# A change to a kernel

A Trainium2 kernel in raw Bass. Each change is traced through the code before it is run; then its result is given, and at the end why.

## The inputs

The reference program's inputs, by name, type and shape:

~~~text
x: float32 [16, 128, 256]
ctx_2048: float32 [16, 128, 256]
mask_BxSxS2_ff0: float32 [16, 128, 128]
g_xattn: float32 [4]
g_ffn: float32 [4]
L0_xattn_Wq: float32 [512, 256]
L0_xattn_Wk: float32 [256, 64]
L0_xattn_Wv: float32 [256, 64]
L0_xattn_Wsk: float32 [256, 64]
L0_xattn_Wsv: float32 [256, 64]
L0_xattn_Wo: float32 [256, 256]
L0_ffn_router_w: float32 [8, 256]
L0_ffn_w1: float32 [8, 256, 128]
L0_ffn_w2: float32 [8, 256, 128]
L0_ffn_w3: float32 [8, 128, 256]
L1_xattn_gamma: float32 []
L1_ffn_gate_w: float32 [8, 256]
L1_ffn_expert_w: float32 [8, 256, 256]
L1_ffn_expert_b: float32 [8, 256]
L2_xattn_wq: float32 [256, 256]
L2_xattn_bq: float32 [256]
L2_xattn_wk: float32 [256, 256]
L2_xattn_bk: float32 [256]
L2_xattn_wv: float32 [256, 256]
L2_xattn_bv: float32 [256]
L2_xattn_wo: float32 [256, 256]
L2_xattn_bo: float32 [256]
L2_ffn_factors: float32 [8, 256, 256]
L2_ffn_bias: float32 [256]
L3_ffn_w12: float32 [8, 256, 256]
L3_ffn_w3: float32 [8, 256, 128]
L3_ffn_router_w: float32 [8, 256]
L3_ffn_expert_bias: float32 [8]
L3_ffn_sw1: float32 [1024, 256]
L3_ffn_sw2: float32 [1024, 256]
L3_ffn_sw3: float32 [256, 1024]
~~~

## The kernel

This version passes the check below. Parts that the changes do not touch are left out, as marked.

~~~python
import numpy as np
from contextlib import ExitStack
import concourse.bass as bass
from concourse import mybir
F32 = mybir.dt.float32
BF16 = mybir.dt.bfloat16
F32R = mybir.dt.float32r
U32 = mybir.dt.uint32
ALU = mybir.AluOpType
ACT = mybir.ActivationFunctionType
AX = mybir.AxisListType
NB = 16
T = 128
C = 256
# ... lines 15 to 35 left out
    def __init__(self, sem, per, credit=0, base=0):
        self.sem, self.per, self.credit = sem, per, base + credit
        self.given = credit
    def at(self, item, k):
        return item * self.per + (k + self.credit)
def bass_program(nc, a, out, n_stages=8):
    ctx = ExitStack()
    with ctx:
        def sb(name, shape, dt=F32):
            return ctx.enter_context(nc.sbuf_tensor(name, shape, dt))
        def sem(name):
            return ctx.enter_context(nc.semaphore(name))
# ... lines 48 to 50 left out
        def bank(n, k=1):
            return psum[:, 512 * n:512 * (n + k)]
        x = sb("x", [128, NB, C])
        ident = sb("ident", [128, 128])
        identb = sb("identb", [128, 128], BF16)
        gates = sb("gates", [128, 9])
        loaded_x = [sem("loaded_x0"), sem("loaded_x1")]
        loaded_later = sem("loaded_later")
        loaded_c = sem("loaded_c")
        gates_ready = sem("gates_ready")
        x_done = Flag(sem("x_done"), 1)
        stats = sb("stats", [128, 4, 6])
        mv = sb("mv", [128, 4, 2])
        veps = sb("veps", [128, 4, 1])
        rstd = sb("rstd", [128, 4, 1])
        minus_half = sb("minus_half", [128, 1])
        xn = sb("xn", [128, 2, 2, C])
# ... lines 68 to 76 left out
        ext0 = sb("ext0", [128, 6144], BF16)
# ... lines 78 to 83 left out
        PT = sb("PT", [128, 12 * 512])
# ... lines 85 to 96 left out
        rden = sb("rden", [128, 512])
        bc_sb = sb("bc_sb", [128, 512])
# ... lines 99 to 124 left out
        dl = sb("dl", [128, 2, 1])
        th = sb("th", [128, 2, 8])
        wk = sb("wk", [128, 2, 2])
        den = sb("den", [128, 2, 1])
        oh = sb("oh", [128, 2, 2, TOP_E])
# ... lines 130 to 136 stand in the diff
        v_raw = sb("v_raw", [128, 2, 2 * 128])
# ... lines 138 to 145 stand in the diff
        gg = sb("gg", [128, 1])
        cnat = sb("cnat", [128, 2, C])
# ... lines 148 to 164 left out
        q_tmp = sb("q_tmp", [128, C])
# ... lines 166 to 181 left out
        def over(at, name, shape, dt=F32):
# ... lines 183 to 194 left out
        hTf = over(rden_at, "hTf", [128, 4, 2 * T])
        parts_at = here()
# ... lines 197 to 203 stand in the diff
        eb_split = Flag(sem("eb_split"), 5, 1)
        factors = PT[:, 2048:6144]
        fsum_ready = sem("fsum_ready")
        escr = nc.dram_tensor("escr", (3, TOP_E * C), BF16, kind="Internal").ap()
        kscr = nc.dram_tensor("kscr", (NB, 3, 128, C), BF16, kind="Internal").ap()
        qscr = nc.dram_tensor("qscr", (2, 3, 128, C), BF16, kind="Internal").ap()
# ... lines 210 to 215 left out
        def stage_flags(s, names, n_items=NB):
            for n, per, credit in names:
                count = NB // 2 if n[-1] in "01" else NB if (n, per, credit) in LN else n_items
                if (n, credit) not in shared:
                    shared[n, credit] = [sem(n + (f"_{credit}" if credit else "")), 0]
                entry = shared[n, credit]
                f[s, n] = Flag(entry[0], per, credit, entry[1])
                entry[1] += per * count
        given = set()
        def give(eng, keys):
            for key in keys:
                fl = f.get(key)
                if fl and fl.given and (key[1], fl.given) not in given:
                    given.add((key[1], fl.given))
                    eng.sem_inc(fl.sem, fl.given)
        LN = [("stats", 1, 0), ("mv", 1, 0), ("veps", 1, 0), ("rstd", 1, 0), ("xn", 1, 0)]
# ... lines 232 to 238 left out
        def ff_flags(s):
# ... lines 240 to 250 left out
            if s in (1, 7):
# ... lines 252 to 261 stand in the diff
                             ("mxT_psum", 1, 0), ("mxT", 1, 0), ("st", 1, 0), ("p", 2, 2), ("pv", 1, 0), ("pvc", 1, 0), ("pvT", 1, 0), ("rden", 1, 0), ("on", 1, 0),
                             ("oquant", 6, 0), ("oT_psum", 1, 0), ("oT", 1, 0), ("y", 1, 0), ("fin", 2, 0)])
        ff_flags(5)
        stage_flags(6, LN + [("w7_raw0", 16, 0), ("w7_raw1", 16, 0), ("w7_high", 1, 0), ("w7_low", 1, 0), ("ctx_loaded0", 16, 0), ("ctx_loaded1", 16, 0), ("rows_loaded0", 16, 0), ("rows_loaded1", 16, 0), ("s_psum", 1, 0), ("s", 1, 0), ("y", 1, 0)])
        ff_flags(7)
        ends[0] = (x_done.sem, NB)
# ... lines 268 to 270 left out
        for n, s in enumerate((2, 4, 6)):
            ends[s] = (x_done.sem, NB * (n + 2))
        block = ctx.enter_context(nc.Block())
        def plain(eng):
            eng.sem_inc(waited, 1)
# ... lines 276 to 286 left out
        def ln_stats(s, dve, b, slot, i4):
            F = lambda n: f[s, n]
            nc.vector.bn_stats(stats[:, i4], x[:, b]).then_inc(F("stats").sem, 1)
            dve.wait_ge(F("stats").sem, F("stats").at(b, 1))
            plain(dve)
            nc.vector.bn_aggr(mv[:, i4], stats[:, i4]).then_inc(F("mv").sem, 1)
        def ln_apply(s, dve, b, i4, out_):
            F = lambda n: f[s, n]
            dve.wait_ge(F("rstd").sem, F("rstd").at(b, 1))
            nc.vector.tensor_scalar(out_, x[:, b], mv[:, i4, 0:1], rstd[:, i4], ALU.subtract, ALU.mult).then_inc(F("xn").sem, 1)
        def rstd_step(st, pool):
            F = lambda n: f[st, n]
            def rs(b, s):
                pool.wait_ge(F("mv").sem, F("mv").at(b, 1))
                plain(pool)
                nc.gpsimd.tensor_scalar(veps[:, s], mv[:, s, 1:2], EPS_LN, None, ALU.add).then_inc(F("veps").sem, 1)
                pool.wait_ge(F("veps").sem, F("veps").at(b, 1))
                nc.gpsimd.tensor_tensor(rstd[:, s], veps[:, s], minus_half[:], ALU.pow).then_inc(F("rstd").sem, 1)
            return rs
        def pool_stage(st, pool):
            rs = rstd_step(st, pool)
# ... lines 308 to 311 left out
        def split3(V, eng, src, dst, res, fl, item, k0=0):
# ... lines 313 to 323 left out
        def pipeline(eng, first, body, last, ahead=1, n_items=NB):
            first()
            body(None, 0, ahead, 0, ahead // 2, 0)
            loops = (n_items - 1 - ahead) // 2
# ... lines 328 to 344 left out
        def s0_dve(dve):
            F = lambda n: f[0, n]
            V = nc.vector
            def wait(n, b, k):
                dve.wait_ge(F(n).sem, F(n).at(b, k))
# ... lines 350 to 365 left out
            def normalise(p):
                wait("pvT", p, 1)
                pv = bank(2).rearrange("p (m w) -> p m w", w=32)
                V.reciprocal(rden[:, 0:32].rearrange("p (m u) -> p m u", u=2), pv[:, :, 16:18]).then_inc(F("rden").sem, 1)
                wait("rden", p, 1)
                V.tensor_tensor(o_n[:].rearrange("p q h -> p (q h)").rearrange("p (m u d) -> p m u d", u=2, d=D0),
                                pv[:, :, 0:16].rearrange("p m (u d) -> p m u d", u=2),
                                rden[:, 0:32].rearrange("p (m u) -> p m u", u=2).unsqueeze(3).to_broadcast([128, 16, 2, D0]), ALU.mult).then_inc(F("on").sem, 1)
# ... lines 374 to 376 left out
            def maxima(b, k):
                fill = SCORE_FILLS[k]
                w, m, u0 = QUERY_WINDOWS[fill[0][0]][1], len(fill), 4 * fill[0][0] + fill[0][1]
                wait("sq", b, k + 1)
                src = bank(4, 2).rearrange("p (e c) -> p e c", e=2)[:, :, 0:m * w].rearrange("p e (j w) -> p e j w", w=w)
                V.tensor_reduce(mx0[:, u0:u0 + m].rearrange("p j e -> p e j"), src, axis=AX.X, op=ALU.max, negate=True).then_inc(F("mx").sem, 1)
# ... lines 383 to 386 left out
            def body(i, s, half_i):
                pp, b, n, m = i - 2, i, i + 1, i + 2
# ... lines 389 to 416 left out
                    V.tensor_copy(mxq0[:].rearrange("p b q -> p (b q)"), bank(4).bitcast(BF16)[:, 0:512]).then_inc(F("mxT").sem, 1)
# ... lines 418 to 421 left out
            def wait(n, b, k):
                act.wait_ge(F(n).sem, F(n).at(b, k))
# ... lines 424 to 462 left out
            def wait(n, b, k):
                pe.wait_ge(F(n).sem, F(n).at(b, k))
# ... lines 465 to 510 left out
                t.then_inc(F("sq").sem, 1)
# ... lines 512 to 528 left out
                t.then_inc(F("st").sem, 1)
# ... lines 530 to 596 left out
                    values(p, 1 - s, VALUE_TILES[2:6]).then_inc(F("pv").sem, 1)
# ... lines 598 to 604 left out
                    t.then_inc(F("mxT_psum").sem, 1)
# ... lines 606 to 612 left out
            def wait(n, b, k):
                pool.wait_ge(F(n).sem, F(n).at(b, k))
                plain(pool)
# ... lines 616 to 645 left out
            def body(i, s, half_i):
                b, n, m = i, i + 1, i + 2
                if among(m):
                    rs(m, s)
                if among(n):
                    k_split(n, 1 - s)
                if among(b):
                    place_values(b, s)
                    context(b, s, half_i)
# ... lines 655 to 659 left out
        def quant(dve, src, dst, sc, tmp, fl, item, k0, amax_done=False):
# ... lines 661 to 719 left out
                nc.vector.bn_aggr(mv[:, 2 * s + u], stats[:, 2 * s + u]).then_inc(F("mv").sem, 1)
# ... lines 721 to 725 left out
            pe.wait_ge(F("xn").sem, F("xn").at(2 * p + 1, 1))
# ... lines 727 to 852 left out
            def first():
                ff_front_pe(st, pe, 0, 0)
                router_pe(st, pe, 0, 0)
# ... lines 856 to 885 left out
            def first():
                if st == 1:
                    act.wait_ge(w_loaded[1], 16)
                    split_weights(0)
                    split_weights(1)
                ff_front_act(st, act, 0, 0)
                router_act(st, act, 0)
# ... lines 893 to 909 left out
        def glu_dve(st, dve):
# ... lines 911 to 925 left out
            def add(b, s, i):
                acc = F("acc")
                dve.wait_ge(F("y").sem, F("y").at(b, i + 1))
                if i > 0:
                    dve.wait_ge(acc.sem, acc.at(b, i))
                for u in range(2):
                    t = V.scalar_tensor_tensor(x[:, 2 * b + u], bank(4 + i % 2)[:, C * u:C * (u + 1)], cw[:, s, u, i:i + 1], x[:, 2 * b + u], ALU.mult, ALU.add)
                t.then_inc(acc.sem, 1)
            def first():
                ff_front_dve(st, dve, 0, 0)
                if st == 1:
                    split_weights(0)
                low_x(st, dve, 0, 0)
                if st == 1:
                    split_weights(1)
                for k in range(ROUTE_STEPS[st]):
                    router_step(st, dve, 0, 0, k)
# ... lines 943 to 984 left out
        def s3_pe(pe):
            F = lambda n: f[3, n]
            MM = nc.tensor.matmul
            def first():
                ff_front_pe(3, pe, 0, 0)
                router_pe(3, pe, 0, 0)
# ... lines 991 to 1012 left out
        def s3_act(act):
# ... lines 1014 to 1016 left out
            def first():
                for j in range(4):
                    if j == 1:
                        front(0, 0)
                    nc.scalar.copy(w3h[:, :, 512 * j:512 * (j + 1)], w3e[:, :, 512 * j:512 * (j + 1)]).then_inc(w3_high, 1)
            pipeline(act, first, lambda p, b, n, s, turn, turn_b: front(n, 1 - s) if n is not None else None, lambda p, s: None, n_items=NB // 2)
        def s3_dve(dve):
# ... lines 1024 to 1028 left out
            def first():
                ff_front_dve(3, dve, 0, 0)
                split_weights(0)
                low_x(3, dve, 0, 0)
                for k in range(ROUTE_STEPS[3]):
                    router_step(3, dve, 0, 0, k)
                for j in range(1, 4):
                    split_weights(j)
            def body(p, b, n, s, turn, turn_b):
# ... lines 1038 to 1041 left out
                for j in range(4):
                    dve.wait_ge(F("y").sem, F("y").at(b, j + 1))
                    for e in range(2):
                        for u in range(2):
# ... lines 1046 to 1048 left out
                            nc.vector.scalar_tensor_tensor(x[:, 2 * b + u], bank(2 + 2 * (j % 2) + u)[:, C * e:C * (e + 1)], cw[:, s, u, 2 * j + e:2 * j + e + 1],
                                                           x[:, 2 * b + u], ALU.mult, ALU.add).then_inc(acc.sem, 1)
# ... lines 1051 to 1061 left out
            def body(p, b, n, s, turn, turn_b):
                pe.wait_ge(F("xnT").sem, F("xnT").at(b, 1))
                if n is not None:
                    ff_front_pe(5, pe, n, 1 - s)
                pe.wait_ge(F("acc").sem, F("acc").at(b, -1))
                for u in range(2):
                    for c in range(NC):
                        t = nc.tensor.matmul(bank(2 + s)[:, C * u:C * (u + 1)], xnT[:, s, c, T * u:T * (u + 1)], fsum[:, c], start=(c == 0), stop=(c == NC - 1))
                t.then_inc(F("y").sem, 1)
# ... lines 1071 to 1075 left out
        def s5_dve(dve):
            F = lambda n: f[5, n]
            V = nc.vector
            def first():
                ff_front_dve(5, dve, 0, 0)
                ff_front_dve(5, dve, 1, 1)
            def body(p, b, n, s, turn, turn_b):
                xs = x[:, bass.ds(2 * b, 2)]
                V.tensor_tensor(xs, xs, fb[:].unsqueeze(1).to_broadcast([128, 2, C]), ALU.add).then_inc(F("bias").sem, 1)
# ... lines 1085 to 1087 left out
                dve.wait_ge(F("bias").sem, F("bias").at(b, 1))
                dve.wait_ge(F("y").sem, F("y").at(b, 1))
# ... lines 1090 to 1137 stand in the diff
            P.memset(tail[:, 0:816], 0.0).then_inc(v2_ready, 1)
# ... lines 1139 to 1264 stand in the diff
                sp.dma_start(ctxT[:, s], a["ctxT"][:, b]).then_inc(F(f"ctx_loaded{s}").sem, 16)
                sp.dma_start(msk[:, s, 0], a["mask"][:, b]).then_inc(F(f"msk_loaded{s}").sem, 16)
# ... lines 1267 to 1269 left out
            with sp.Fori(0, NB // 2 - 1) as i:
# ... lines 1271 to 1275 left out
        def s4_pool(pool):
            F = lambda n: f[4, n]
            P = nc.gpsimd
            rs = rstd_step(4, pool)
            def split(b, s, turn, wait=True):
                pool.wait_ge(F(f"msk_loaded{s}").sem, F(f"msk_loaded{s}").at(turn, 32))
                plain(pool)
                if wait:
                    pool.wait_ge(F("st").sem, F("st").at(b, -1))
                    plain(pool)
                P.tensor_copy(mskp[:, s, :, 0], msk[:, s]).then_inc(F("msk").sem, 1)
                pool.wait_ge(F("msk").sem, F("msk").at(b, 1))
                P.tensor_tensor(mskp[:, s, :, 1], msk[:, s], mskp[:, s, :, 0].bitcast(F32), ALU.subtract).then_inc(F("msk").sem, 1)
# ... lines 1289 to 1296 left out
        def s4_dve(dve):
            F = lambda n: f[4, n]
            V = nc.vector
            def wait(n, b, k):
                dve.wait_ge(F(n).sem, F(n).at(b, k))
            def quantise(b, s):
                wait("xn", b, 1)
                quant(dve, xn[:, s, 0], qx[:], qsc[:, s], qt_f[:], F("quant"), b, 0)
            def scale(b, s):
# ... lines 1306 to 1315 left out
            def finish(p):
                wait("pvT", p, 1)
                pv = bank(3).rearrange("p (h w) -> p h w", w=32)
                V.reciprocal(rden[:, 0:16].unsqueeze(2), pv[:, :, 16:17]).then_inc(F("rden").sem, 1)
# ... lines 1320 to 1322 left out
                                rden[:, 0:16].rearrange("p (r g) -> p r g", r=4).unsqueeze(3).to_broadcast([128, 4, 4, 16]), ALU.mult).then_inc(F("on").sem, 1)
# ... lines 1324 to 1335 left out
            def first():
                ln_stats(4, dve, 0, None, 0)
                ln_apply(4, dve, 0, 0, xn[:, 0, 0])
                quantise(0, 0)
                scale(0, 0)
# ... lines 1341 to 1345 left out
                    V.tensor_reduce(mx4[:, 8 * k:8 * k + 8], bank(4 + 2 * k, 2).rearrange("p (h l) -> p h l", h=8), axis=AX.X, op=ALU.max, negate=True).then_inc(F("mx").sem, 1)
# ... lines 1347 to 1351 left out
                V.tensor_copy(mxq4[0:48, :], bank(2).bitcast(BF16)[0:48, 0:128]).then_inc(F("mxT").sem, 1)
# ... lines 1353 to 1364 left out
        def s4_act(act):
            F = lambda n: f[4, n]
            A = nc.scalar
            def wait(n, b, k):
                act.wait_ge(F(n).sem, F(n).at(b, k))
# ... lines 1370 to 1382 left out
            def first():
                copy_x(0)
                copy_k(0, 0)
                copy_q(0, 0)
# ... lines 1387 to 1404 left out
        def s4_pe(pe):
            F = lambda n: f[4, n]
            MM = nc.tensor.matmul
            def wait(n, b, k):
                pe.wait_ge(F(n).sem, F(n).at(b, k))
# ... lines 1410 to 1445 left out
                t.then_inc(F("pv").sem, 1)
# ... lines 1447 to 1462 left out
            def first():
                transpose_x(0)
                project(0, 0, 0)
                transpose_q(0)
# ... lines 1467 to 1476 left out
                t.then_inc(F("sq").sem, 1)
# ... lines 1478 to 1484 left out
                nc.tensor.transpose(bank(2).bitcast(BF16)[0:48, 0:128], mxp4[:].rearrange("p r h -> p (r h)"), identb[:]).then_inc(F("mxT_psum").sem, 1)
# ... lines 1486 to 1494 left out
                t.then_inc(F("st").sem, 1)
# ... lines 1496 to 1533 left out
        def s6_dve(dve):
# ... lines 1535 to 1538 left out
            def first():
                norm(0, 0)
                norm(1, 1)
            def body(p, b, n, s, turn, turn_b):
                if n is not None:
                    dve.wait_ge(F("s_psum").sem, F("s_psum").at(b, 1))
                    norm(n, s)
                dve.wait_ge(F("w7_high").sem, F("w7_high").at(b, 1))
                nc.vector.tensor_tensor(w7l[:, bass.ds(b * W7C, W7C)], w7_raw[:, s], w7h[:, bass.ds(b * W7C, W7C)].bitcast(F32), ALU.subtract).then_inc(F("w7_low").sem, 1)
                dve.wait_ge(F("y").sem, F("y").at(b, 1))
                nc.vector.scalar_tensor_tensor(x[:, b], bank(4 + s)[:, 0:C], gates[:, 3:4], x[:, b], ALU.mult, ALU.add).then_inc(x_done.sem, 1)
# ... lines 1550 to 1559 left out
        def s6_pe(pe):
            F = lambda n: f[6, n]
            MM = nc.tensor.matmul
            def scores(b, s, turn):
                pe.wait_ge(F("xn").sem, F("xn").at(b, 1))
                pe.wait_ge(F(f"rows_loaded{s}").sem, F(f"rows_loaded{s}").at(turn, 16))
                for n in range(2):
                    t = MM(bank(2 + s)[:, C * n:C * (n + 1)], xn[:, s, 0, 128 * n:128 * (n + 1)], cnat[:, s], start=True, stop=True)
                t.then_inc(F("s_psum").sem, 1)
            def body(p, b, n, s, turn, turn_b):
                if n is not None:
                    scores(n, 1 - s, turn)
                pe.wait_ge(F(f"ctx_loaded{s}").sem, F(f"ctx_loaded{s}").at(turn_b, 16))
                pe.wait_ge(F("s").sem, F("s").at(b, 1))
                pe.wait_ge(x_done.sem, b + (3 * NB - 1))
# ... lines 1575 to 1581 left out
        def ctx_split(pool, fetch):
            def one(b, u, turn):
                first = isinstance(b, int) and b < 2
                last = isinstance(b, int) and b >= NB - 2
                pool.wait_ge(c_in[u], turn * 16 + 16)
                plain(pool)
                if not first:
                    pool.wait_ge(c_out[u], turn * 16)
                split3(nc.gpsimd, pool, cnat[:, u], lambda n: cparts[:, u, n], cres[:], c_parts, b)
                pool.wait_ge(c_parts.sem, c_parts.at(b, 4))
                pool.dma_start(kscr[b].rearrange("r p n -> p r n"), cparts[:, u]).then_inc(c_out[u], 16)
# ... lines 1593 to 1596 left out
        def _(sp):
# ... lines 1598 to 1602 left out
            sp.dma_start(ext0[:, 0:2400], a["ext0"].bitcast(BF16)).then_inc(loaded_s0, 16)
            sp.dma_start(w0o, a["w0o"]).then_inc(loaded_s0, 16)
            sp.dma_start(x[:, 2:NB], a["x"][:, 2:NB]).then_inc(loaded_x[1], 16)
            sp.dma_start(arena[:, 0:10240], a["w13"]).then_inc(w_loaded[1], 16)
# ... lines 1607 to 1613 stand in the diff
                sp.dma_start(wq_n, a["w4n"].rearrange("p (w o c) -> p w o c", w=2, o=2)).then_inc(w_loaded[4], 16)
            if n_stages > 2:
# ... lines 1616 to 1619 left out
            if n_stages > 3:
# ... lines 1621 to 1629 left out
            for q in range(4):
                if n_stages == 8:
                    sp.wait_ge(f[7, "acc"].sem, f[7, "acc"].at(2 * q + 2, 0))
                else:
                    sp.wait_ge(*ends[n_stages - 1])
# ... lines 1635 to 1637 left out
        def _(act):
# ... lines 1639 to 1645 left out
            A.activation(gates[:, 0:8], gates[:, 0:8], ACT.Tanh).then_inc(gates_ready, 1)
# ... lines 1647 to 1653 stand in the diff
                if 0 < s < n_stages:
                    stage_over(act, s)
                    if s == 1:
                        act.wait_ge(loaded_later, LOADS_1)
                    prog()
        @block.vector
        def _(dve):
            V = nc.vector
            V.memset(minus_half[:], -0.5)
            V.memset(v0[:, 0], 0.0)
# ... lines 1664 to 1670 stand in the diff
            dve.wait_ge(zero_ready, 2)
# ... lines 1672 to 1674 left out
            give(dve, [(s, n) for s in (1, 3, 5, 7) for n in ("h", "acc", "lg")])
# ... lines 1676 to 1683 left out
            V.tensor_tensor(gg[:], gates[:, 1:2], gates[:, 8:9], ALU.mult).then_inc(G.sem, 1)
            dve.wait_ge(G.sem, 1)
            s0_dve(dve)
            if n_stages > 1:
                stage_over(dve, 1)
                dve.wait_ge(loaded_later, LOADS_1)
# ... lines 1690 to 1705 left out
            if n_stages > 5:
                stage_over(dve, 5)
                V.tensor_scalar(fb[:], fb[:], gates[:, 6:7], None, ALU.mult).then_inc(G.sem, 1)
# ... lines 1709 to 1717 left out
        def _(pool):
            P = nc.gpsimd
# ... lines 1720 to 1737 left out
            for s in range(1, n_stages):
# ... lines 1739 to 1741 left out
                elif s == 4:
# ... lines 1743 to 1745 left out
                    P.tensor_copy(fsum, fv[:, 0]).then_inc(fsum_ready, 1)
                    for k in range(1, 8):
                        pool.wait_ge(fsum_ready, k)
                        P.tensor_tensor(fsum, fsum, fv[:, k], ALU.add).then_inc(fsum_ready, 1)
# ... lines 1750 to 1756 left out
        def _(pe):
# ... lines 1758 to 1761 left out
            for s, prog in enumerate((None, lambda: glu_pe(1, pe), lambda: (s4_weights_pe(pe) if n_stages > 4 else None, s2_pe(pe)), lambda: s3_pe(pe), lambda: s4_pe(pe),
                                      lambda: s5_pe(pe), lambda: s6_pe(pe), lambda: glu_pe(7, pe))):
                if 0 < s < n_stages:
                    stage_over(pe, s)
                    if s in (1, 3):
                        pe.wait_ge(w_loaded[1], 16)
                        pe.wait_ge(loaded_later, LOADS_1)
# ... lines 1769 to 1774 left out
                    if s == 7:
# ... lines 1776 to 1782 stand in the diff
        return ((u + 0x7FFF + ((u >> 16) & 1)) >> 16).astype(np.uint16)
    def back(bits):
        return (bits.astype(np.uint32) << 16).view(np.float32)
    def chunks(w):
        return np.ascontiguousarray(w.reshape(NC, 128, -1).transpose(1, 0, 2))
    d = {}
    d["x"] = np.ascontiguousarray(inp["x"].transpose(1, 0, 2))
    d["ctxT"] = np.ascontiguousarray(inp["ctx_2048"].reshape(NB, T, NC, 128).transpose(3, 0, 2, 1))
# ... lines 1791 to 1834 left out
    s1, s2 = (inp[n].reshape(8, 128, C).transpose(0, 2, 1) for n in ("L3_ffn_sw1", "L3_ffn_sw2"))
    down = np.concatenate([inp["L3_ffn_w3"].transpose(0, 2, 1), inp["L3_ffn_sw3"].T.reshape(8, 128, C)])
    d["w7"] = np.ascontiguousarray(np.concatenate(units(np.concatenate([w12[:, :, :128], s1]), np.concatenate([w12[:, :, 128:], s2]), down), 1))
    d["wr"] = np.ascontiguousarray(np.stack([chunks(inp[n].T) for n in ("L0_ffn_router_w", "L1_ffn_gate_w", "L3_ffn_router_w")], 1))
    d["iota8"] = np.ascontiguousarray(np.broadcast_to(np.arange(8, dtype=np.float32), (128, 8)))
    d["sbias"] = np.ascontiguousarray(np.broadcast_to(inp["L3_ffn_expert_bias"], (128, 8)))
# ... lines 1841 to 1849 stand in the diff
    d["bkc"] = np.ascontiguousarray(inp["L2_xattn_bk"].reshape(2, 2, 4, 16).transpose(0, 2, 1, 3).reshape(2, 128).T)
    d["wvT"] = chunks(inp["L2_xattn_wv"].T)
    d["rows4"] = np.ascontiguousarray(np.broadcast_to(np.stack([inp["L2_xattn_bq"], inp["L2_xattn_bv"], inp["L2_xattn_bo"]]), (128, 3, C)))
    d["w4n"] = np.ascontiguousarray(np.stack([inp[n].reshape(2, 128, C).transpose(1, 0, 2) for n in ("L2_xattn_wq", "L2_xattn_wo")], 1).reshape(128, -1))
    d["mask"] = np.ascontiguousarray(inp["mask_BxSxS2_ff0"].transpose(1, 0, 2))
    d["maskT"] = np.ascontiguousarray(inp["mask_BxSxS2_ff0"].transpose(2, 0, 1))
    sel = np.zeros((96, 16, 128), np.float32)
# ... lines 1857 to 1876 left out
~~~

## The check

Each version is built for the chip and then run in the instruction-level simulator with its race detector on. The run must end, and the outputs must be finite and agree with the reference within bounds. A version can fail by a data race, a semaphore race, a deadlock, NaN or inf, wrong values, a read of memory that it has not written, or a refusal by the build. The simulator fills memory that was never written with NaN and refuses most reads of bytes that still belong to an earlier tile. The race detector takes semaphore waits and drains, with what follows from them, as order. Queue order serves between TensorE's matmuls and transposes, except in the row-tile case below; on another engine it does not order a compute instruction's write after an earlier compute instruction's read, whatever the distance. It also counts as data races, when nothing orders them, two engines on one PSUM bank and 32-partition quadrant, reads included; two matmuls from different row tiles of one tiling mode into one bank and quadrant; and two Pool instructions in which different Q7 cores both read or both write the same 16 partitions, the cores being counted from each operand's start partition. A wait on an engine's compute instruction covers its earlier compute instructions. Most reads of SBUF or PSUM bytes last written under another tensor's name are refused, padding included.

## Change 1, to the kernel above

~~~diff
--- before.py
+++ after.py
@@ -130,7 +130,7 @@
         ohs = sb("ohs", [128, 2, 2, TOP_E])
         cw = sb("cw", [128, 2, 2, TOP_E])
         sil = sb("sil", [128, 2, 2 * T])
-        qop = ext0[0:96, 0:4096].rearrange("p (s h n) -> p s h n", s=2, h=8)
+        qop = ext0[0:120, 0:6144].rearrange("p (s h n) -> p s h n", s=3, h=8)
         xparts_at = here()
         xparts = sb("xparts", [128, 2, 3, C], BF16)
         xres = sb("xres", [128, C])
@@ -138,8 +138,6 @@
         v2 = tail[:, 0:768].rearrange("p (s l m w) -> p s l m w", s=2, l=2, m=4)
         ones2 = tail[:, 768:816]
         v2_ready = sem("v2_ready")
-        sel2 = sb("sel2", [96, 8, 128], BF16)
-        mxq2 = sb("mxq2", [96, C], BF16)
         mx2 = sb("mx2", [128, 2, 8])
         mxr2 = sb("mxr2", [128, 2, 8])
         mxp2 = sb("mxp2", [128, 2, 3, 8], BF16)
@@ -197,7 +195,8 @@
         W7C = W7 // NB
         w7_raw = over(parts_at, "w7_raw", [128, 2, W7C])
         with nc.sbuf_tensor("q_parts", [128, 2, H0, R0], BF16) as q_parts:
-            kop = q_parts[:].rearrange("p s h r -> p (s h r)")[0:96].rearrange("p (s h n) -> p s h n", s=2, h=8)
+            kop01 = q_parts[:].rearrange("p s h r -> p (s h r)")[0:120].rearrange("p (s h n) -> p s h n", s=2, h=8)
+        kop = [kop01[:, 0], kop01[:, 1], PT[0:120, 4096:5120].bitcast(BF16).rearrange("p (h n) -> p h n", h=8)]
         mskp = sb("mskp", [128, 2, 2, 2, T], F32R)
         ident_r = sb("ident_r", [128, 128], F32R)
         eb_in, eb_out, eb_loaded = sem("eb_in"), sem("eb_out"), sem("eb_loaded")
@@ -252,10 +251,11 @@
                 names += [("up", n, 0), ("silu", n, 0), ("h", n, 2)]
             stage_flags(s, names, NB // 2)
         ff_flags(1)
-        stage_flags(2, LN + [("parts", 5, 0), ("q_stored0", 16, 0), ("q_stored1", 16, 0), ("q_loaded0", 96, 0), ("q_loaded1", 96, 0),
-                             ("k_loaded0", 96, 0), ("k_loaded1", 96, 0), ("v_loaded0", 16, 0), ("v_loaded1", 16, 0), ("v", 1, 0),
-                             ("sq", 4, 0), ("mx", 4, 0), ("mparts", 4, 0), ("mxT_psum", 1, 0), ("mxT", 1, 0), ("st", 4, 0), ("p", 4, 2),
+        stage_flags(2, LN + [("parts", 4, 0), ("q_stored0", 16, 0), ("q_stored1", 16, 0), ("v_loaded0", 16, 0), ("v_loaded1", 16, 0), ("v", 1, 0),
+                             ("sq", 4, 0), ("mx", 4, 0), ("mparts", 4, 0), ("mxT_psum", 1, 0), ("mxT", 2, 0), ("st", 4, 0), ("p", 4, 0),
                              ("pv", 1, 0), ("rden", 1, 0), ("on", 1, 0)])
+        sel2_in = sem("sel2_in")
+        k_in2, q_in2 = ([sem(f"{n}_in2_{u}") for u in range(3)] for n in "kq")
         ff_flags(3)
         stage_flags(4, LN + [("ctx_loaded0", 16, 0), ("ctx_loaded1", 16, 0), ("msk_loaded0", 32, 0), ("msk_loaded1", 32, 0), ("msk", 2, 0), ("quant", 6, 0), ("xT_psum", 1, 0), ("xT", 1, 0), ("q_psum", 1, 0), ("k_psum", 1, 0),
                              ("qdve", 3, 0), ("k", 2, 0), ("qT_psum", 1, 0), ("qT", 1, 0), ("sq", 1, 0), ("mx", 2, 0), ("mparts", 4, 0),
@@ -1090,48 +1090,67 @@
                 V.scalar_tensor_tensor(xs, bank(2 + s).rearrange("p (u c) -> p u c", u=2), gs5[:], xs, ALU.mult, ALU.add).then_inc(F("acc").sem, 1)
             pipeline(dve, first, body, lambda p, s: None, ahead=2, n_items=NB // 2)
         POS_Q, POS_K = (0, 1, 0, 1, 0, 2), (0, 0, 1, 1, 2, 0)
+        def s2_turns(body):
+            for i in range(-3, NB + 2):
+                body(i, i % 2)
+        def inside(b):
+            return 0 <= b < NB
         def s2_sp(sp):
             F = lambda n: f[2, n]
-            def load_k(b, s):
+            def wait(n, b, k):
+                sp.wait_ge(F(n).sem, F(n).at(b, k))
+            def load_k(n):
                 for r in range(6):
-                    sp.dma_start(kop[16 * r:16 * (r + 1), s], kscr[b, POS_K[r]].rearrange("(h d) n -> d h n", d=16)).then_inc(F(f"k_loaded{s}").sem, 16)
-            def load_v(b, s):
-                sp.dma_start(v_raw[:, s], a["ctxT16"][:, b]).then_inc(F(f"v_loaded{s}").sem, 16)
-            def store_q(b, s, turn):
-                sp.wait_ge(F("parts").sem, F("parts").at(b, 5))
-                sp.dma_start(qscr[s].rearrange("r p n -> p r n"), xparts[:, s]).then_inc(F(f"q_stored{s}").sem, 16)
-            def load_q(b, s, turn):
-                sp.wait_ge(F(f"q_stored{s}").sem, F(f"q_stored{s}").at(turn, 16))
-                for r in range(6):
-                    sp.dma_start(qop[16 * r:16 * (r + 1), s], qscr[s, POS_Q[r]].rearrange("(h d) n -> d h n", d=16)).then_inc(F(f"q_loaded{s}").sem, 16)
+                    sp.dma_start(kop[n % 3][16 * r:16 * (r + 1)], kscr[n, POS_K[r]].rearrange("(h d) n -> d h n", d=16)).then_inc(k_in2[n % 3], 16)
+            def load_v(n):
+                sp.dma_start(v_raw[:, n % 2], a["ctxT16"][:, n]).then_inc(F(f"v_loaded{n % 2}").sem, 16)
+            for k in range(3):
+                sp.dma_start(kop[k][96:120].rearrange("p h n -> p (h n)"), a["sel2"].bitcast(BF16)).then_inc(sel2_in, 16)
             for u in range(2):
                 sp.wait_ge(c_out[u], 16 * (NB // 2))
-            for b in range(2):
-                load_k(b, b)
-                load_v(b, b)
+            for n in range(2):
+                load_k(n)
+                load_v(n)
             stage_over(sp, 2)
-            for b in range(2):
-                store_q(b, b, 0)
-                load_q(b, b, 0)
-            with sp.Fori(0, NB // 2 - 1) as i:
-                for u in range(2):
-                    b, n = i * 2 + u, i * 2 + (u + 2)
-                    store_q(n, u, i + 1)
-                    sp.wait_ge(F("st").sem, F("st").at(b, 4))
-                    load_k(n, u)
-                    load_q(n, u, i + 1)
-                    sp.wait_ge(F("v").sem, F("v").at(b, 1))
-                    load_v(n, u)
+            load_k(2)
+            def body(i, s):
+                n, sn = i + 3, 1 - s
+                if not inside(n):
+                    return
+                wait("parts", n, 4)
+                sp.dma_start(qscr[sn].rearrange("r p n -> p r n"), xparts[:, sn]).then_inc(F(f"q_stored{sn}").sem, 16)
+                if i >= 0:
+                    wait("st", i, 4)
+                    load_k(n)
+                wait(f"q_stored{sn}", n // 2, 16)
+                for r in range(6):
+                    sp.dma_start(qop[16 * r:16 * (r + 1), n % 3], qscr[sn, POS_Q[r]].rearrange("(h d) n -> d h n", d=16)).then_inc(q_in2[n % 3], 16)
+                if n >= 2:
+                    wait("v", n - 2, 1)
+                    load_v(n)
+            s2_turns(body)
         def s2_pool(pool):
             F = lambda n: f[2, n]
             P = nc.gpsimd
             rs = rstd_step(2, pool)
-            def lay(b, s, turn, wait=True):
-                pool.wait_ge(F(f"v_loaded{s}").sem, F(f"v_loaded{s}").at(turn, 16))
+            def wait(n, b, k):
+                pool.wait_ge(F(n).sem, F(n).at(b, k))
                 plain(pool)
-                if wait:
-                    pool.wait_ge(F("pv").sem, F("pv").at(b, -1))
-                    plain(pool)
+            def normalise(n, s):
+                wait("rstd", n, 1)
+                P.tensor_scalar(xn[:, s, 0], x[:, n], mv[:, s, 0:1], rstd[:, s], ALU.subtract, ALU.mult).then_inc(F("xn").sem, 1)
+            def operands(n, s):
+                wait("xn", n, 1)
+                if n >= 2:
+                    wait(f"q_stored{s}", n // 2 - 1, 16)
+                split3(P, pool, xn[:, s, 0], lambda r: xparts[:, s, r], xres[:], F("parts"), n)
+            def add(p):
+                wait("on", p, 1)
+                P.tensor_tensor(x[:, p], x[:, p], q_tmp[:], ALU.add).then_inc(x_done.sem, 1)
+            def lay(b, s):
+                wait(f"v_loaded{s}", b // 2, 16)
+                if b >= 2:
+                    wait("pv", b - 2, 1)
                 raw = v_raw[:, s].rearrange("p (l m e d) -> p l m e d", l=2, e=2, d=16)
                 P.tensor_copy(v2[:, s, :, :, 0:16], raw[:, :, :, 0])
                 P.tensor_copy(v2[:, s, :, :, 32:48], raw[:, :, :, 1]).then_inc(F("v").sem, 1)
@@ -1139,126 +1158,145 @@
             pool.wait_ge(v2_ready, 1)
             P.memset(ones2[:, 0:16], 1.0)
             P.memset(ones2[:, 32:48], 1.0).then_inc(v2_ready, 1)
-            rs(0, 0)
-            rs(1, 1)
-            lay(0, 0, 0, False)
-            rs(2, 0)
-            lay(1, 1, 0, False)
-            loops = (NB - 4) // 2
-            with pool.Fori(0, loops) as i:
-                for u in range(2):
-                    rs(i * 2 + (u + 3), (u + 1) % 2)
-                    lay(i * 2 + (u + 2), u, i + 1)
-            b = NB - 3
-            rs(b + 2, (b + 2) % 2)
-            lay(b + 1, (b + 1) % 2, (b + 1) // 2)
-            lay(b + 2, (b + 2) % 2, (b + 2) // 2)
+            def body(i, s):
+                pp, b, n = i - 2, i, i + 3
+                if inside(n):
+                    rs(n, 1 - s)
+                    normalise(n, 1 - s)
+                if inside(pp):
+                    add(pp)
+                if inside(n):
+                    operands(n, 1 - s)
+                if inside(b):
+                    lay(b, s)
+            s2_turns(body)
         def s2_dve(dve):
             F = lambda n: f[2, n]
             V = nc.vector
             def wait(n, b, k):
                 dve.wait_ge(F(n).sem, F(n).at(b, k))
-            def operands(b, s):
-                ln_apply(2, dve, b, s, xn[:, s, 0])
-                P = F("parts")
-                wait("xn", b, 1)
-                split3(V, dve, xn[:, s, 0], lambda n: xparts[:, s, n], xres[:], P, b)
-                V.tensor_copy(dl[:, 0, 0:1], dl[:, 0, 0:1]).then_inc(P.sem, 1)
-            def finish(p):
+            def reciprocals(p, s):
                 wait("pv", p, 1)
-                V.reciprocal(bc_sb[:, 0:C], bank(3)[:, C:2 * C]).then_inc(F("rden").sem, 1)
+                if p > 0:
+                    wait("on", p - 1, 1)
+                V.reciprocal(bc_sb[:, 0:C], bank(2 + s)[:, C:2 * C]).then_inc(F("rden").sem, 1)
+            def scale(p, s):
                 wait("rden", p, 1)
-                V.scalar_tensor_tensor(q_tmp[:], bank(3)[:, 0:C], gg[:], bc_sb[:, 0:C], ALU.mult, ALU.mult).then_inc(F("on").sem, 1)
-                wait("on", p, 1)
-                V.tensor_tensor(x[:, p], x[:, p], q_tmp[:], ALU.add).then_inc(x_done.sem, 1)
-            def first():
-                for b in range(2):
-                    ln_stats(2, dve, b, None, b)
-                for b in range(2):
-                    operands(b, b)
-                if n_stages > 4:
+                if p > 0:
+                    dve.wait_ge(x_done.sem, NB + p)
+                V.scalar_tensor_tensor(q_tmp[:], bank(2 + s)[:, 0:C], gg[:], bc_sb[:, 0:C], ALU.mult, ALU.mult).then_inc(F("on").sem, 1)
+            def maxima(b, k):
+                wait("sq", b, k + 1)
+                V.tensor_reduce(mx2[:, k // 2, 4 * (k % 2):4 * (k % 2) + 4], bank(4 - 4 * (k % 2), 2).rearrange("p (h l) -> p h l", h=4),
+                                axis=AX.X, op=ALU.max, negate=True).then_inc(F("mx").sem, 1)
+            def body(i, s):
+                pp, b, n = i - 2, i, i + 3
+                if inside(b):
+                    maxima(b, 0)
+                    maxima(b, 1)
+                if inside(n):
+                    if n >= 2:
+                        wait("xn", n - 2, 1)
+                    ln_stats(2, dve, n, None, 1 - s)
+                if inside(pp):
+                    reciprocals(pp, s)
+                if inside(b):
+                    maxima(b, 2)
+                if inside(pp):
+                    scale(pp, s)
+                if i == -1 and n_stages > 4:
                     s4_weights_dve(dve)
-            def body(p, b, n, s, turn, turn_b):
-                if n is not None:
-                    ln_stats(2, dve, n, None, s)
-                for k in range(4):
-                    wait("sq", b, k + 1)
-                    V.tensor_reduce(mx2[:, k // 2, 4 * (k % 2):4 * (k % 2) + 4], bank(4 + 2 * (k % 2), 2).rearrange("p (h l) -> p h l", h=4),
-                                    axis=AX.X, op=ALU.max, negate=True).then_inc(F("mx").sem, 1)
-                wait("mx", b, 4)
-                split3(V, dve, mx2[:], lambda n: mxp2[:, :, n], mxr2[:], F("mparts"), b)
-                wait("mxT_psum", b, 1)
-                V.tensor_copy(mxq2[0:24, :], bank(1).bitcast(BF16)[0:24, 0:256]).then_inc(F("mxT").sem, 1)
-                if p is not None:
-                    finish(p)
-                if n is not None:
-                    operands(n, s)
-            pipeline(dve, first, body, lambda p, s: finish(p), ahead=2)
+                if inside(b):
+                    maxima(b, 3)
+                    wait("mx", b, 4)
+                    split3(V, dve, mx2[:], lambda n: mxp2[:, :, n], mxr2[:], F("mparts"), b)
+            s2_turns(body)
         def s2_act(act):
             F = lambda n: f[2, n]
-            def body(p, b, n, s, turn, turn_b):
-                for k in range(4):
-                    act.wait_ge(F("st").sem, F("st").at(b, k + 1))
-                    nc.scalar.activation(PT[:, 1024 * k:1024 * (k + 1)], bank(4 + 2 * (k % 2), 2), ACT.Exp, scale=0.25).then_inc(F("p").sem, 1)
-            pipeline(act, lambda: None, body, lambda p, s: None, ahead=2)
+            def body(i, s):
+                p, b = i - 1, i
+                if inside(p):
+                    for k in range(4):
+                        act.wait_ge(F("st").sem, F("st").at(p, k + 1))
+                        nc.scalar.activation(PT[:, 1024 * k:1024 * (k + 1)], bank(6, 2), ACT.Exp, scale=0.25).then_inc(F("p").sem, 1)
+                if inside(b):
+                    act.wait_ge(F("mxT_psum").sem, F("mxT_psum").at(b, 1))
+                    src = bank(2 + s).bitcast(BF16)[0:24, 0:256].unsqueeze(1).to_broadcast([24, 4, C])
+                    for e in range(2):
+                        nc.scalar.copy(qop[96:120, b % 3].rearrange("p (m e) n -> p m e n", e=2)[:, :, e], src).then_inc(F("mxT").sem, 1)
+            s2_turns(body)
         def s2_pe(pe):
             F = lambda n: f[2, n]
             MM = nc.tensor.matmul
             def wait(n, b, k):
                 pe.wait_ge(F(n).sem, F(n).at(b, k))
-            def values(b, s, parts):
-                ptv = PT[:, 0:4096].rearrange("p (m e l q) -> p m e l q", m=4, e=2, l=2)
-                wait("v", b, 1)
-                wait("p", b, 4)
-                if parts[0] == 0:
-                    pe.wait_ge(x_done.sem, b + NB)
+            def scores(b, k):
+                if k < 2:
+                    if b > 0:
+                        wait("mx", b - 1, k + 3)
+                else:
+                    wait("mx", b, k - 1)
+                if k == 0:
+                    pe.wait_ge(q_in2[b % 3], b // 3 * 96 + 96)
+                    pe.wait_ge(k_in2[b % 3], b // 3 * 96 + 96)
+                qt, h0 = k // 2, 4 * (k % 2)
+                for h in range(4):
+                    t = MM(bank(4 - 4 * (k % 2), 2)[:, 256 * h:256 * (h + 1)], qop[0:96, b % 3, h0 + h, 128 * qt:128 * (qt + 1)], kop[b % 3][0:96, h0 + h], start=True, stop=True)
+                t.then_inc(F("sq").sem, 1)
+            def key_scores(p, k):
+                wait("mxT", p, 1 + k // 2)
+                if p > 0 or k > 0:
+                    wait("p", p, k)
+                e, lt = k // 2, k % 2
+                for m in range(4):
+                    h = 2 * m + e
+                    t = MM(bank(6, 2)[:, 256 * m:256 * (m + 1)], kop[p % 3][:, h, 128 * lt:128 * (lt + 1)], qop[:, p % 3, h], start=True, stop=True)
+                t.then_inc(F("st").sem, 1)
+            def values(p, s, k):
+                e, lt = k // 2, k % 2
+                if k == 0:
+                    wait("v", p, 1)
+                    wait("mxT", p, 2)
+                    if p >= 2:
+                        wait("on", p - 2, 1)
+                wait("p", p, k + 1)
+                for what in range(2):
+                    for m in range(4):
+                        g = (v2[:, s, lt, m] if what == 0 else ones2)[:, 16 * e:16 * e + 32]
+                        t = MM(bank(2 + s)[32 * m:32 * (m + 1), C * what:C * (what + 1)], g, PT[:, 1024 * k + 256 * m:1024 * k + 256 * (m + 1)],
+                               start=(k == 0 and what == 0), stop=(k == 3), skip_group_check=True)
+                return t
+            pe.wait_ge(v2_ready, 2)
+            pe.wait_ge(sel2_in, 48)
+            def body(i, s):
+                p, b, n = i - 1, i, i + 1
+                if inside(p):
+                    key_scores(p, 0)
+                if inside(b):
+                    scores(b, 2)
+                if inside(p):
+                    key_scores(p, 1)
+                    values(p, 1 - s, 0)
+                if inside(b):
+                    scores(b, 3)
+                if inside(p):
+                    key_scores(p, 2)
+                    values(p, 1 - s, 1)
+                    key_scores(p, 3)
+                    values(p, 1 - s, 2)
+                if inside(n):
+                    scores(n, 0)
+                if inside(b):
+                    wait("mparts", b, 4)
                     plain(pe)
-                for k in parts:
-                    e, lt = k // 2, k % 2
-                    for what in range(2):
-                        for m in range(4):
-                            g = (v2[:, s, lt, m] if what == 0 else ones2)[:, 16 * e:16 * e + 32]
-                            t = MM(bank(3)[32 * m:32 * (m + 1), C * what:C * (what + 1)], g, ptv[:, m, e, lt],
-                                   start=(k == 0 and what == 0), stop=(k == 3), skip_group_check=True)
-                if parts[-1] == 3:
-                    t.then_inc(F("pv").sem, 1)
-            def body(p, b, n, s, turn, turn_b):
-                wait(f"q_loaded{s}", turn_b, 96)
-                wait(f"k_loaded{s}", turn_b, 96)
-                for k in range(4):
-                    if k < 2:
-                        wait("p", b, k - 1)
-                    else:
-                        wait("mx", b, k - 1)
-                    qt, h0 = k // 2, 4 * (k % 2)
-                    for h in range(4):
-                        t = MM(bank(4 + 2 * (k % 2), 2)[:, 256 * h:256 * (h + 1)], qop[:, s, h0 + h, 128 * qt:128 * (qt + 1)], kop[:, s, h0 + h], start=True, stop=True)
-                    t.then_inc(F("sq").sem, 1)
-                    if p is not None and k == 1:
-                        values(p, 1 - s, range(0, 2))
-                if p is not None:
-                    values(p, 1 - s, range(2, 3))
-                wait("mparts", b, 4)
-                plain(pe)
-                for qt in range(2):
-                    t = nc.tensor.transpose(bank(1).bitcast(BF16)[0:24, 128 * qt:128 * (qt + 1)], mxp2[:, qt].rearrange("p r h -> p (r h)"), identb[:])
-                t.then_inc(F("mxT_psum").sem, 1)
-                if p is not None:
-                    values(p, 1 - s, range(3, 4))
-                wait("mxT", b, 1)
-                for k in range(4):
-                    if k < 2:
-                        wait("mx", b, 3 + k)
-                    else:
-                        wait("p", b, k - 1)
-                    for j in range(2):
-                        h = 2 * k + j
-                        for lt in range(2):
-                            o = bank(4 + 2 * (k % 2) + j)[:, 256 * lt:256 * (lt + 1)]
-                            MM(o, sel2[:, h], mxq2[:], start=True, stop=False)
-                            t = MM(o, kop[:, s, h, 128 * lt:128 * (lt + 1)], qop[:, s, h], start=False, stop=True)
-                    t.then_inc(F("st").sem, 1)
-            pipeline(pe, lambda: pe.wait_ge(v2_ready, 2), body, lambda p, s: values(p, s, range(4)), ahead=2)
+                    for qt in range(2):
+                        t = nc.tensor.transpose(bank(2 + s).bitcast(BF16)[0:24, 128 * qt:128 * (qt + 1)], mxp2[:, qt].rearrange("p r h -> p (r h)"), identb[:])
+                    t.then_inc(F("mxT_psum").sem, 1)
+                if inside(p):
+                    values(p, 1 - s, 3).then_inc(F("pv").sem, 1)
+                if inside(n):
+                    scores(n, 1)
+            s2_turns(body)
         def s4_sp(sp):
             F = lambda n: f[4, n]
             def load(b, s):
@@ -1607,7 +1645,6 @@
             for t, name in ((wr, "wr"), (iota8, "iota8"), (sbias, "sbias"), (bkc, "bkc"), (fb, "fb")):
                 sp.dma_start(t[:], a[name]).then_inc(loaded_later, 16)
             sp.dma_start(rows4[:, 0:3], a["rows4"]).then_inc(loaded_later, 16)
-            sp.dma_start(sel2[:], a["sel2"].bitcast(BF16)).then_inc(loaded_later, 16)
             s0_sp(sp)
             if n_stages > 1:
                 stage_over(sp, 1)
@@ -1647,7 +1684,7 @@
             for s in range(2):
                 A.copy(q_parts[:, s, :, 48:64], q_const[:].rearrange("p (h r) -> p h r", h=H0))
                 A.copy(k_parts[:, s, :, :, 48:64], k_const[:].rearrange("p (c h r) -> p c h r", c=2, h=HK0)).then_inc(gates_ready, 1)
-            give(act, [(2, "p")])
+            give(act, [(4, "p")])
             s0_act(act)
             for s, prog in enumerate((None, lambda: glu_act(1, act), lambda: s2_act(act), lambda: s3_act(act), lambda: s4_act(act),
                                       lambda: s5_act(act), lambda: s6_act(act), lambda: glu_act(7, act))):
@@ -1664,7 +1701,6 @@
             V.memset(qpad[:], 0.0)
             V.memset(onesf[:], 1.0)
             V.memset(ones96[:], 1.0)
-            V.memset(mxq2[:], 0.0)
             V.memset(mxq4[:], 0.0)
             V.memset(dl[:], 0.0)
             V.memset(th[:], 0.0).then_inc(zero_ready, 1)
@@ -1776,7 +1812,7 @@
                         pe.wait_ge(f[6, "w7_low"].sem, NB)
                     prog()
 LOADS_0 = 16 * (2 + 2 + 4)
-LOADS_1 = 16 * 7
+LOADS_1 = 16 * 6
 def layouts(inp):
     def bf16(v):
         u = np.ascontiguousarray(v, np.float32).view(np.uint32).astype(np.uint64)
@@ -1841,9 +1877,7 @@
     d["eb"] = np.ascontiguousarray(inp["L1_ffn_expert_b"].reshape(128, 16))
     d["ctx"] = np.ascontiguousarray(inp["ctx_2048"].transpose(1, 0, 2))
     d["ctxT16"] = np.ascontiguousarray(inp["ctx_2048"].reshape(NB, 8, 16, 2, 128).transpose(4, 0, 3, 1, 2).reshape(128, NB, 256))
-    sel = np.zeros((96, 8, 128), np.float32)
-    for h in range(8):
-        sel[h:24:8, h] = 1.0
+    sel = np.broadcast_to(np.tile(np.eye(8, dtype=np.float32), (3, 1))[:, :, None], (24, 8, C)).reshape(24, -1)
     d["sel2"] = bf16(sel)
     wk = inp["L2_xattn_wk"].T.reshape(C, 2, 2, 4, 16).transpose(0, 1, 3, 2, 4)
     d["wkT"] = np.ascontiguousarray(chunks(wk.reshape(C, -1)).reshape(128, NC, 2, 128))
~~~

### Trace

1. The diff, in order.
- `qop` goes from `ext0[0:96, 0:4096]`, two slots, to `ext0[0:120, 0:6144]`, three slots.
- The `sel2` and `mxq2` tensors go.
- `kop` becomes three slots: two in `q_parts`, one in `PT[0:120, 4096:5120]`.
- Flags: `parts` 5 to 4, `mxT` 1 to 2, `p` credit 2 to 0; `q_loaded*` and `k_loaded*` become `q_in2[3]`, `k_in2[3]`; `sel2_in` is new.
- `s2_sp`, `s2_pool`, `s2_dve`, `s2_act`, `s2_pe` are rewritten as turns i = -3..17. LayerNorm apply, split and residual add move to Pool.
- Banks: scores 4,5 and 0,1; key scores 6,7; values and transposes 2+s.
- `sel2` loading moves into `s2_sp`; `LOADS_1` becomes 16*6; `give` names `(4, "p")`; the `mxq2` memset goes; host `sel` becomes (24, 2048).

2. Shapes. 3*8*256 = 6144 fills `qop`. 1024 fp32 columns of `PT` are 2048 bf16, or 8*256. ACT writes `PT[:, 0:4096]`, so slot 2 lies outside. `kop[k][96:120]` takes 24 rows of 2048, as host `sel` gives. Row 96+8r+h' is one only for head h', so the K=120 product adds the three maxima parts of head h. The arithmetic agrees with the removed pair of matmuls.

3. Counts. One DMA fewer leaves 6*16 in `LOADS_1`. Does `parts` reach 4 per item? `c_parts.at(b, 4)` after `split3` and `("mparts", 4, 0)` show four increments; the fifth was the removed `dl` copy. Credit 2 for `p` now belongs only to a stage 4 flag among the printed ones, and `give(act, [(4, "p")])` supplies it. `sel2_in` reaches 48 from three DMAs and PE waits for all 48.

4. Are rows 96:120 of `qop` written before use? ACT's two copies write even and odd heads, and `key_scores` waits `mxT` at `1 + k // 2`, with `h = 2 * m + e`. ACT's overwrite of slot b%3 comes after its waits on all four `st` of b-1, which cover `key_scores(b-3)`. Output partitions 96..119 and PSUM input partitions 0..23 are legal for ScalarE. This closes.

5. PSUM banks 2 and 3. In turn i, `values(i-1)` uses bank 2+(1-s) and the transposes of i use bank 2+s. Could DVE still be reading item i-2 there? `scale(pp, s)` precedes `maxima(b, 3)` and `split3` on DVE, and PE waits `mparts` 4. Values then wait `mxT` 2, after ACT's read. The accumulation start at k=0, what=0 clears each quadrant, and what=1 overwrites clear bits. These banks close.

6. Banks 0, 1, 4 and 5 against `s4_weights_dve`. PE now runs `scores(0, 0)` and `scores(0, 1)` at i=-1 with no `mx` wait, while DVE runs `s4_weights_dve` in its own turn -1. Before, the first unguarded scores used banks 4..7. The banks and waits of `s4_weights_pe` are left out, so this stays open and carries no weight.

7. Pool buffers. `mv` slot 1-s is rewritten after `wait("xn", n - 2, 1)`; `xn`, `rstd` and `xres` are rewritten after later Pool semaphores that cover the earlier readers. `q_tmp` is rewritten only after `x_done` reaches NB+p, that is, after `add(p-1)`. All Pool operands start at partition 0, so each core keeps its own 16 partitions. `xparts` slot n%2 is rewritten after `q_stored` of n-2 in full: for n=2, 0*16+16.

8. DMA slots. For n=3, `load_k(3)` and the q loads into slot 0 follow `wait("st", 0, 4)`, so PE has finished with slot 0. Values of `q_in2[0]`: 96 after item 0, 192 after item 3. PE waits `b // 3 * 96 + 96`. No increment of the next item is issued before PE has passed the earlier wait.

9. The DRAM bounce buffer is still two slots: `qscr[sn]`. It is written by the store of item n and read by six loads of item n:
`sp.dma_start(qop[16 * r:16 * (r + 1), n % 3], qscr[sn, POS_Q[r]]...).then_inc(q_in2[n % 3], 16)`.
Is the store of item n ordered after the loads of n-2?
First trips: i=-3 has s=1, sn=0, n=0, so SP stores `qscr[0]`, waits `q_stored0` = 16 and issues six reads of `qscr[0]`. i=-2 does the same with `qscr[1]`. i=-1 has sn=0, n=2: SP waits `parts` of item 2 and stores `qscr[0]` again. No SP line waits on `q_in2`.

10. Could `parts(2)` imply it? Pool's turn -1 waits `mv(2)`, its own `veps`, `rstd` and `xn`, then `q_stored0` at 16. That last wait covers the store of item 0, not the reads after it. DVE's `mv(2)` waits `xn(0)` and its own statistics. There is no `add`, `lay` or `maxima` yet, so no path leads through PE, the only engine that waits on `q_in2`. The reads of item 0 and the write of item 2 are unordered.

11. Does queue order close it? All are issued from SP. The Trainium skill's DMA page says that nothing orders DMAs across the 16 engines and that the completion semaphore is the ordering a kernel author has. Its guarantee that an earlier descriptor finished reading holds only within one queue of one SDMA engine. The check, too, takes waits and drains as order.

12. A middle trip: i=5 stores n=8 over `qscr[0]`, last read by the loads of item 6. `parts(8)` follows Pool's `add(3)`, so DVE's `maxima(5, 2)`, so PE's `scores(5, 2)`. PE waits `q_in2` for item 6 only at `scores(6, 0)`, later in that turn. SP's previous waits, `st(4, 4)` and `v(5)`, also precede or bypass that point. The last store, n=15 at i=12, has the same gap against item 13. In the removed code, `operands(n)` came after `wait("mxT_psum", b, 1)` with b=n-2, and PE had waited `q_loaded` for that b; that edge went with the move to Pool and the look-ahead of three.

13. Deadlock: `lay(i)` waits `pv(i-2)` from PE turn i-1, and SP's `wait("v", n - 2, 1)` at SP turn i-1 needs Pool turn i, whose `operands(i+3)` needs only the q store of i+1, already issued. No cycle appears.

14. Ranking. The rewrite of `qscr` with item n beside the reads of n-2 is unordered on every schedule, first at item 2 over item 0. Step 6 could add a bank conflict, of the same class. The forecast is a data race on DRAM, reported before any comparison of values.

Verdict before the run: it fails with a data race (chance of passing: 10 in 100).

### Result

The version passed the check. It also gave the right result on a Trainium2 chip.

## Why change 1 passed

A near version failed with a data race:

~~~text
RaceCondition: Single-core race (core 0)
WRITE(bc_sb) without proper synchronization with prior op READ(bc_sb) which is DVE instruction #993, but this WRITE is only synchronized with DVE instructions through #992.
Prior Instruction I-3442 : DVE TensorScalarPtr wait:S[x_done]>=30 out=[dt.float32@q_tmp_set:[[256, 128], [1, 256]]] in=[dt.float32@psum_set+1024:[[4096, 128], [1, 256]], dt.float32@gg_set:[[1, 128], [1, 1]], dt.float32@bc_sb_set:[[512, 128], [1, 256]]] op0=AluOpType.mult reverse0=False op1=AluOpType.mult reverse1=False apply_transpose=False is_tensor_scalar_addr=False is_scalar_tensor_tensor=True is_tensor_tensor_scan=False negate_second_output=False  update:S[on]++1
[cut]
~~~

From that version to this one:

~~~diff
--- before.py
+++ after.py
@@ -1178,4 +1178,6 @@
             def reciprocals(p, s):
                 wait("pv", p, 1)
+                if p > 0:
+                    wait("on", p - 1, 1)
                 V.reciprocal(bc_sb[:, 0:C], bank(2 + s)[:, C:2 * C]).then_inc(F("rden").sem, 1)
             def scale(p, s):
@@ -1683,5 +1685,5 @@
                 A.copy(q_parts[:, s, :, 48:64], q_const[:].rearrange("p (h r) -> p h r", h=H0))
                 A.copy(k_parts[:, s, :, :, 48:64], k_const[:].rearrange("p (c h r) -> p c h r", c=2, h=HK0)).then_inc(gates_ready, 1)
-            give(act, [(2, "p")])
+            give(act, [(4, "p")])
             s0_act(act)
             for s, prog in enumerate((None, lambda: glu_act(1, act), lambda: s2_act(act), lambda: s3_act(act), lambda: s4_act(act),
~~~

The easiest place to break is `bc_sb`, one buffer for all items. `reciprocals(p)` overwrites what `scale(p - 1)` read, both on DVE, where the check does not let queue order put a write after an earlier read.

In the near version the message's `x_done>=30` is `NB + p` with p=14, so the read is `scale(14)` and the write is likely `reciprocals(15)`. "Only synchronized ... through #992" fits `wait("rden", p, 1)`, which covers `reciprocals(14)` only. Up to turn 15 `wait("mx", b, 4)` follows each `scale` and covers it; in turns 16 and 17 no `maxima` runs. `wait("on", p - 1, 1)` closes the gap.

`qscr` also holds. Before storing item n, SP has passed `wait(f"q_stored{sn}", n // 2, 16)` for item n-1, whose store it issued after the loads of item n-2. A full-count wait on a later 16-engine DMA of the same queue covers the earlier reads. On the chip, that store spans 128 partitions, so by the Trainium skill's DMA page all 16 engines report, each having finished earlier reads.

The other differing line matters too: `p` of stage 2 has credit 0, so `give(act, [(2, "p")])` would add nothing and stage 4 would lack its 2, likely a hang (the near version had this line too, but its message reports only the race in stage 2).

The trace in hindsight. Step 9 reads the lines correctly; steps 10 to 12 went wrong. Step 10 says "no path leads through PE" and "unordered", looking only for a wait on `q_in2`. It checked Pool's wait for the store of item 0 but not SP's own wait in turn -2 for the store of item 1, issued after item 0's six loads. Step 12 likewise omits `q_stored` from "SP's previous waits". Step 11 cites the guarantee that an earlier descriptor has finished reading, then drops it; with a k=16 store on the same SP queue and a full count of 16, it applies on every engine. Step 14 therefore ranks a race that does not exist.

No step visited `bc_sb`, although `if p > 0: wait("on", p - 1, 1)` was printed in `reciprocals`. The last turns, without `maxima`, would have shown why it is needed. Step 3 closed the `give` line correctly.

To carry over. When a DRAM bounce buffer is reused, check whether a full-count wait on a later 16-engine DMA of the same queue covers the earlier reads. When a single buffer is rewritten on DVE, run the drain turns, where guarded branches and the waits inside them drop out.
